# A change to a kernel

A Trainium2 kernel in raw Bass. Each change is traced through the code before it is run; then its result is given, and at the end why.

## The inputs

From the reference program:

~~~python
kernel_name = 'mk_xattn_ffn_d2_seqx_r4_2a03cb'
~~~

The reference program's inputs, by name, type and shape:

~~~text
x: float32 [4, 512, 512]
ctx_2048: float32 [4, 1024, 512]
mask_BxS2_bk0: bool [4, 1024]
L0_xattn_decay: float32 []
L0_xattn_W_in: float32 [512, 512]
L0_xattn_b_in: float32 [512]
L0_xattn_W_out: float32 [512, 512]
L0_xattn_b_out: float32 [512]
L0_xattn_gamma: float32 [512]
L0_xattn_beta: float32 [512]
L0_ffn_SU_ug: float32 [512]
L0_ffn_SU_dp: float32 [2048]
L0_ffn_Wscale_ug: float32 [4096]
L0_ffn_Wscale_dp: float32 [512]
L0_ffn_W_up: float32 [2048, 512]
L0_ffn_W_gate: float32 [2048, 512]
L0_ffn_W_down: float32 [512, 2048]
L1_ffn_gate_kernel: float32 [512, 32]
L1_ffn_gate_proj: float32 [32, 512, 192]
L1_ffn_up_proj: float32 [32, 512, 192]
L1_ffn_down_proj: float32 [32, 192, 512]
~~~

## The kernel

This version passes the check below. Parts that the changes do not touch are left out, as marked.

~~~python
from contextlib import ExitStack
import numpy as np
import concourse.bass as bass
from concourse import mybir
F32 = mybir.dt.float32
F16 = mybir.dt.float16
U8 = mybir.dt.uint8
I32 = mybir.dt.int32
ALU = mybir.AluOpType
ACT = mybir.ActivationFunctionType
AXX = mybir.AxisListType.X
P = 128
B, S, D, T2 = 4, 512, 512, 1024
KC = D // P
TT = S // P
NT = B * TT
INTER = 2048
FC = INTER // P
NE, M, TOPK = 32, 192, 8
ML = M - P
GU = 2 * M
EW = KC * GU + 2 * D
EH = EW // 2
EL = KC * GU + D
E16 = EW + EL
NTOK = B * S
NTILE = NTOK * TOPK // P + NE
TABLE = NTILE + 8
LIST = NTOK // P
TW = D + NE
U = 8
PU = 2 * U
AHEAD = U - 3
V = 4
NEWTON = 13
MAGIC = 0x5F3759DF
KEYC = T2 // P
EPS = 1e-5
W_S = 256.0
U_S = 32.0
N_S = 32.0
H_S = 64.0
C_S = 64.0
P_S = 1024.0
E_S = 64.0
C_BIN, C_SUG, C_SDP, C_WU, C_WG, C_DEC = 0, KC, 2 * KC, 2 * KC + FC, 2 * KC + 2 * FC, 2 * KC + 3 * FC
NCOL = C_DEC + 1
Q_ROUND = {0: 4, 1: 5, 2: 6, 3: 8}
R_ROUND = {0: 7, 1: 9, 2: 10, 3: 11}
CHOOSE = (None, 3, 3, 2)
def half_keys(n):
    return slice(n * T2 // 2, (n + 1) * T2 // 2)
def copied_before(q):
    return KC * (q + min(q, B))
# ... lines 55 to 70 left out
def wait(eng, sem, value):
    if isinstance(value, int) and value <= 0:
        return
    eng.wait_ge(sem, value)
def wait_apart(eng, sem, value, passed):
    eng.wait_ge(sem, value)
    eng.sem_inc(passed, 1)
def build(nc, a_x, a_ctxT, a_ctx, a_mask, a_winT, a_woutT, a_cols, a_rows, a_wug, a_wdT,
          a_gk, a_exp, a_ident, a_had, a_tri, d_exp, d_list, d_tok, a_out):
    ctx = ExitStack()
    with ctx:
        def sb(name, shape, dt):
            return ctx.enter_context(nc.sbuf_tensor(name, shape, dt))
        def sem(name):
            return ctx.enter_context(nc.semaphore(name))
        X = sb("X", [P, NT * D], F32)
        HT = sb("HT", [P, 8192], F32)
        Z = sb("Z", [P, TT, D], F32)
        SUMM = sb("SUMM", [P, B, D], F32)
        ROWS = sb("ROWS", [P, 4, D], F32)
        COLS = sb("COLS", [P, NCOL], F32)
        BIG = sb("BIG", [P, 24576], F32)
        EX = sb("EX", [P, 3072], F32)
# ... lines 94 to 98 left out
        SG = sb("SG", [P, 2, FC], F32)
# ... lines 100 to 106 left out
        gkl = sb("gkl", [P, KC, NE], F16)
        tri = sb("tri", [P, 4, P], F16)
        RT = sb("RT", [P, 4, TT, NE], F32)
        G = sb("G", [P, 2, TT, NE], F32)
        SEL = sb("SEL", [P, TT, NE], F16)
        SELS = sb("SELS", [P, NE], F16)
        M8 = sb("M8", [P, TT, 8], F32)
        RS = sb("RS", [P, 2, TT], F32)
        RI = sb("RI", [P, 3, TT * NE], I32)
        RP = sb("RP", [P, TT * NE], F32)
        EOFF = sb("EOFF", [P, TT, NE], F32)
        POS = sb("POS", [P, 2, TT, 8], I32)
        IDS = sb("IDS", [P, NT], I32)
        IDC = sb("IDC", [P, 2, TT], I32)
        TROW = sb("TROW", [P, TABLE], F32)
        first = sb("first", [1, 16], F32)
        PS = ctx.enter_context(nc.psum_tensor("PS", [P, 8, 512], F32))
        def f16(t, start, shape):
            n = int(np.prod(shape)) // 2
            v = t[:, start:start + n].bitcast(F16)
            if len(shape) == 2:
                return v.rearrange("p (a b) -> p a b", a=shape[0])
            return v
        def f32(t, start, shape):
            v = t[:, start:start + int(np.prod(shape))]
            if len(shape) == 2:
                return v.rearrange("p (a b) -> p a b", a=shape[0])
            return v
# ... lines 135 to 141 left out
        WA = [f32(X, TT * D, (FC, P)), f32(X, 2 * TT * D, (FC, P)), f32(HT, 2048, (FC, P))]
        WB = f32(X, 3 * TT * D, (FC, P))
# ... lines 144 to 151 left out
        def had_hi(b, k):
            return hid[:, bass.ds((b % 2) * (2 * KC * S) + k * S, S)]
        def had_lo(b, k):
            return hid[:, bass.ds((b % 2) * (2 * KC * S) + (KC + k) * S, S)]
        Z16 = Z[:, :, :].bitcast(F16)
        uh = [Z16[:, :, k * 2 * P:k * 2 * P + P] for k in range(KC)]
        ul = [Z16[:, :, k * 2 * P + P:(k + 1) * 2 * P] for k in range(KC)]
        gs = [EX[:, i * 512:(i + 1) * 512] for i in range(2)]
# ... lines 160 to 172 left out
        pr = EX[:, 1024:2048]
        pTh = f16(EX, 2048, (KEYC, P))
        pTl = f16(EX, 2560, (KEYC, P))
        spare_rows = BIG[:, 23552:23552 + NE * LIST].bitcast(I32)
        est = [HT[:, 4096 + i * EH:4096 + (i + 1) * EH] for i in range(2)]
        eoh = f16(HT, 4096 + 2 * EH, (EH,))
        eol = f16(HT, 4096 + 2 * EH + EH // 2, (EH,))
        rh = f16(SUMM[:, :, :].rearrange("p b d -> p (b d)"), 0, (KC, S))
        rl = f16(SUMM[:, :, :].rearrange("p b d -> p (b d)"), KC * S // 2, (KC, S))
        we = f16(BIG, 0, (2 * E16,))
        o = E16
        xg = [BIG[:, o + i * TW:o + (i + 1) * TW] for i in range(U)]
        o += U * TW
        yt = [BIG[:, o + i * D:o + (i + 1) * D] for i in range(V)]
        o += V * D
        xh = [f16(BIG, o + i * D // 2, (KC, P)) for i in range(2)]
# ... lines 189 to 193 left out
        o += 4 * P
        eah = [f16(BIG, o + i * P, (2 * P,)) for i in range(2)]
        eal = [f16(BIG, o + (2 + i) * P, (2 * P,)) for i in range(2)]
        zrow = BIG[:, o + 4 * P:o + 4 * P + TW]
        o = [0]
        def ex(n, dt=F32, p=P):
            v = EX[0:p, o[0]:o[0] + n]
            o[0] += n
            return v if dt is F32 else v.bitcast(dt)
        IDX = ex(NE * LIST + 1, I32)
        TCMP = ex(TABLE // 2, F16)
        CE = ex(1)
        CI = ex(2, I32)
        CH = ex(1, F16)
        TWK = ex(4 * TABLE, p=1).rearrange("p (a t) -> p a t", a=4)
        TAB = ex(5 * TABLE, I32, p=1).rearrange("p (a t) -> p a t", a=5)
        TCUM = ex(NE, I32, p=1)
        GIX = ex(U, I32)
        def xt(tile):
            return X[:, bass.ds(tile * D, D)]
        s_const, s_rows, s_wio, s_x, s_gk, s_mask, s_out = (sem(n) for n in (
# ... lines 215 to 229 left out
        s_z, s_h = sem("mixer_ln_step"), sem("normalised")
# ... lines 231 to 236 left out
        s_passed, s_ppassed, s_spassed = sem("wait_passed"), sem("pool_wait_passed"), sem("sync_wait_passed")
        s_bias, s_val = sem("bias_ready"), sem("valid_ready")
        s_cth, s_ctl, s_cnh, s_cnl = (sem(n) for n in ("keys_hi", "keys_lo", "values_hi", "values_lo"))
# ... lines 240 to 243 left out
        s_gkh, s_gkl, s_rc0 = sem("router_hi"), sem("router_lo"), sem("router_consts")
        s_lg, s_L, s_m8, s_mr, s_sel, s_dif, s_rex, s_gx, s_gs, s_grc, s_G = (sem(n) for n in (
            "logits_product", "logits_ready", "top8_ready", "top8_replaced", "selection_ready", "logits_minus_max",
            "router_exp", "selected_exp", "selected_sum", "selected_inverse", "routing_weights_ready"))
        s_rkp, s_rk, s_ro, s_pos, s_idc, s_ss = (sem(n) for n in (
            "rank_product", "rank_copied", "place_step", "places_ready", "batch_ids_ready", "selected_so_far"))
        s_ids = [sem(f"ids_listed{i}") for i in range(2)]
        s_idu = sem("places_used")
        s_lst, s_zst, s_gst, s_res, s_zr, s_spare, s_idx = (sem(n) for n in (
            "lists_cleared", "tokens_stored", "routing_weights_stored", "residual_stored", "zero_row_ready",
            "spare_rows_cleared", "lists_landed"))
        s_tp, s_tq, s_tab = sem("table_product"), sem("table_step"), sem("tables_ready")
        s_wl = sem("expert_landed")
        s_gi = sem("tile_rows_ready")
        s_xg = [sem(f"tile_gathered{i}") for i in range(U)]
        s_add = [sem(f"tile_added{i}") for i in range(V)]
        s_xt, s_xh, s_xl, s_ug, s_es, s_ea, s_at, s_ah2, s_al2, s_ed, s_y = (sem(n) for n in (
# ... lines 261 to 264 left out
        def _(sp):
# ... lines 266 to 274 left out
            sp.dma_start(ROWS[:, :, :], a_rows).then_inc(s_rows, 16)
            sp.dma_start(ident[:, :], a_ident).then_inc(s_rows, 16)
            sp.dma_start(had[:, :, :], a_had).then_inc(s_rows, 16)
            sp.dma_start(tri[:, :, :], a_tri).then_inc(s_rows, 16)
            sp.wait_ge(s_rc0, 1)
            sp.dma_start(d_list.rearrange("(p c) a -> p (c a)", p=P), spare_rows).then_inc(s_lst, 16)
            sp.dma_start(gk[:, :, :], a_gk.rearrange("(k p) e -> p k e", p=P)).then_inc(s_gk, 16)
            sp.wait_ge(s_wd[2], 16)
            for c in range(FC // 2):
# ... lines 284 to 318 left out
            def load_keys(b):
                sp.wait_ge(s_ctl, b + 1)
                sp.dma_start(cTst, a_ctxT[b].rearrange("(k p) t -> p k t", p=P)).then_inc(s_cT, 16)
            def load_values(b):
                if b:
                    sp.wait_ge(s_cnl, b)
                sp.dma_start(cNst, a_ctx[b].rearrange("(c p) d -> p c d", p=P)).then_inc(s_cN, 16)
            def store_routed(b):
                rows = d_tok[b * S:(b + 1) * S, :].rearrange("(t p) w -> p t w", p=P)
                sp.wait_ge(s_h, TT * (R_ROUND[b] + 1))
                sp.dma_start(rows[:, :, 0:D], Z[:, :, :]).then_inc(s_zst, 16)
                sp.wait_ge(s_G, b + 1)
                sp.dma_start(rows[:, :, D:TW], G[:, b % 2, :, :]).then_inc(s_gst, 16)
            sp.wait_ge(s_dn, B * FC)
            load_values(0)
            sp.wait_ge(s_eo, 1 + 64 * NE)
            load_keys(1)
            load_values(1)
            load_keys(2)
            load_values(2)
            store_routed(0)
            load_keys(3)
            load_values(3)
            store_routed(1)
            store_routed(2)
            for b in range(B):
                sp.wait_ge(s_xr, TT * (b + 1))
                sp.dma_start(a_out[b * S:(b + 1) * S, :].rearrange("(t p) d -> p t d", p=P),
                             X[:, b * TT * D:(b + 1) * TT * D].rearrange("p (t d) -> p t d", d=D)).then_inc(s_res, 16)
            store_routed(3)
            def load_expert(e, h):
                src = d_exp[bass.ds(e, 1), :, :].rearrange("a p w -> p (a w)")
                sp.dma_start(we[:, h * E16:(h + 1) * E16], src).then_inc(s_wl, 16)
            load_expert(0, 0)
            sp.wait_ge(s_wl, 16)
            load_expert(1, 1)
            sp.wait_ge(s_zr, 1)
            sp.dma_start(d_tok[NTOK:NTOK + P, :], zrow).then_inc(s_spare, 16)
            sp.dma_start(a_out[NTOK:NTOK + P, :], zrow[:, 0:D]).then_inc(s_spare, 16)
            for i in range(2):
                sp.wait_ge(s_ids[i], B // 2 * 16 * TT * TOPK)
            sp.dma_start(IDX[:, 0:NE * LIST], d_list.rearrange("(p c) a -> p (c a)", p=P)).then_inc(s_idx, 16)
            sp.wait_ge(s_tab, 1)
            with sp.Fori(1, NE // 2) as i:
                for h in range(2):
                    wait_apart(sp, s_wl, i * 32 + 16 * h, s_spassed)
                    done = sp.value_load(TCUM[0:1, bass.ds(i * 2 + (h - 2), 1)], min_val=1, max_val=NTILE + 1)
                    sp.wait_ge(s_ed, done)
                    load_expert(i * 2 + h, h)
            for w in range(V):
                sp.wait_ge(s_add[w], 16 + 16 * (NTILE // V))
        @block.gpsimd
        def _(pool):
            pool.iota(spare_rows, pattern=[[0, NE * LIST]], base=NTOK, channel_multiplier=1).then_inc(s_rc0, 1)
            pool.iota(IDS[:, :], pattern=[[P, NT]], base=0, channel_multiplier=1).then_inc(s_rc0, 1)
            pool.iota(EOFF[:, :, :], pattern=[[0, TT], [LIST, NE]], base=1, channel_multiplier=0,
                      allow_small_or_imprecise_dtypes=True).then_inc(s_rc0, 1)
            pool.memset(SELS[:, :], 0.0).then_inc(s_ss, 1)
            pool.iota(TROW[:, :], pattern=[[1, TABLE]], base=0, channel_multiplier=0,
                      allow_small_or_imprecise_dtypes=True).then_inc(s_rc0, 1)
            for w in range(V):
                pool.dma_start(first[:, 4 * w:4 * w + 4], a_x[0:1, 4 * w:4 * w + 4]).then_inc(s_add[w], 16)
            pool.sem_inc(s_idu, 1)
            pool.sem_inc(s_eo, 1)
            pool.sem_inc(s_ed, 1)
            def load_slice(s):
                pool.dma_start(WA[s % 3], a_wdT[:, s * P:(s + 1) * P].rearrange("(c p) d -> p c d", p=P))\
                    .then_inc(s_wd[s % 3], 16)
# ... lines 387 to 389 left out
            for s in range(4):
                pool.wait_ge(s_wd[s % 3], 16 * (s // 3 + 1))
                src, dst = WA[s % 3], WB
                for n, h in enumerate((1, 2)):
# ... lines 394 to 397 left out
                    pool.tensor_tensor(q[:, :, 0, :], i[:, :, 0, :], i[:, :, 1, :], ALU.add).then_inc(s_fly, 1)
                    pool.tensor_tensor(q[:, :, 1, :], i[:, :, 0, :], i[:, :, 1, :], ALU.subtract).then_inc(s_fly, 1)
                    src, dst = dst, src
                if s == 2:
                    pool.wait_ge(s_sl, 1)
                    load_slice(3)
            pool.wait_ge(s_lst, 16)
            with pool.Fori(0, B // 2) as it:
                for j in range(2):
                    wait_apart(pool, s_pos, it * 2 + (j + 1), s_ppassed)
                    for t in range(TT):
                        for c in range(TOPK):
                            pool.indirect_dma_start(d_list, bass.IndirectOffsetOnAxis(ap=POS[:, j, t, c:c + 1], axis=0),
                                                    IDC[:, j, t:t + 1], None).then_inc(s_ids[j], 16)
                for j in range(2):
                    pool.wait_ge(s_ids[j], it * (16 * TT * TOPK) + 16 * TT * TOPK)
                pool.sem_inc(s_idu, 1)
            pool.wait_ge(s_idx, 16)
            pool.wait_ge(s_tab, 1)
            pool.wait_ge(s_zst, 16 * B)
            pool.wait_ge(s_gst, 16 * B)
            pool.wait_ge(s_res, 16 * B)
            pool.wait_ge(s_spare, 32)
            def gather(t, u, n):
                col = pool.value_load(TAB[0:1, 3, bass.ds(t, 1)], min_val=0, max_val=NE * LIST)
                if n is not None:
                    pool.wait_ge(s_add[u % V], n * 16 + 16)
                pool.tensor_copy(GIX[:, u:u + 1], IDX[:, bass.ds(col, 1)]).then_inc(s_gi, 1)
                wait_apart(pool, s_gi, t + 1, s_ppassed)
                pool.indirect_dma_start(xg[u], None, d_tok, bass.IndirectOffsetOnAxis(ap=GIX[:, u:u + 1], axis=0))\
                    .then_inc(s_xg[u], 16)
            def add(t, u):
                first = pool.value_load(TAB[0:1, 4, bass.ds(t, 1)], min_val=0, max_val=NTILE - 1)
                for w in range(V):
                    pool.wait_ge(s_add[w], ((first + (V - 1 - w)) // V) * 16 + 16)
                wait_apart(pool, s_y, t + 1, s_ppassed)
                pool.indirect_dma_start(a_out, bass.IndirectOffsetOnAxis(ap=GIX[:, u:u + 1], axis=0), yt[u % V], None,
                                        compute_op=ALU.add).then_inc(s_add[u % V], 16)
            for t in range(AHEAD):
                gather(t, t, None)
            for u in range(U):
                gather(u + AHEAD, (u + AHEAD) % U, (u + AHEAD - U) // V + 1 if u + AHEAD >= U else None)
                add(u, u)
            with pool.Fori(1, NTILE // U) as it:
                for u in range(U):
                    t = it * U + u
                    gather(t + AHEAD, (u + AHEAD) % U, it * (U // V) + (u + AHEAD - U) // V + 1)
                    add(t, u)
        @block.scalar
        def _(act):
            act.wait_ge(s_const, 16)
            act.activation(sm[:, 0:1], COLS[:, C_DEC:C_DEC + 1], ACT.Sigmoid).then_inc(s_dec, 1)
            def fold_split_hi(s):
                act.wait_ge(s_fly, 4 * (s + 1))
                wait(act, s_w2p, 4 * s)
                act.activation(Sh, WA[s % 3], ACT.Copy, scale=W_S).then_inc(s_sh, 1)
            def fold_hi(s):
                act.wait_ge(s_w2p, 4 * s + 4)
                act.activation(w2h[:, :, s * P:(s + 1) * P], PS[:, 4:8, :].rearrange("p g (c n) -> p (g c) n", n=P), ACT.Copy,
                               scale=1.0 / N_S).then_inc(s_w2h, 1)
            def ffn_weights_hi(first, last):
                for c in range(first, last):
                    act.wait_ge(s_ws[c], 16)
                    if c >= 4:
                        act.wait_ge(s_wul, c - 1)
                    act.activation(wug[:, c, 0:KC * 512], wst[c].rearrange("p k f -> p (k f)"), ACT.Copy, scale=W_S)\
                        .then_inc(s_wuh, 1)
# ... lines 465 to 470 left out
            def chunk_hi(b, k):
                transposed_hi(b * 4 + (k + 1), uh[k], 2 + k % 2, COLS[:, C_SUG + k:C_SUG + k + 1])
# ... lines 473 to 481 left out
            def split_half(e, h):
                act.wait_ge(s_est[h], e * 16 + 16)
                act.wait_ge(s_eo, e * 64 + (1 + 32 * h))
                act.activation(eoh, est[h], ACT.Copy, scale=E_S).then_inc(s_eh, 1)
# ... lines 486 to 495 left out
                        split_half(b * (FC // 2) + i, p)
            fold_split_hi(0)
            act.wait_ge(s_summ, B)
            act.wait_ge(s_lst, 16)
            fold_hi(0)
            fold_split_hi(1)
            ffn_weights_hi(0, 2)
# ... lines 503 to 518 left out
            def round_hi(q, k, dst, bank):
                transposed_hi(q * 4 + (k + 1), dst, bank, H_S)
# ... lines 521 to 601 left out
            def tile_hi(t, p):
                landed = act.value_load(TAB[0:1, 1, bass.ds(t, 1)], min_val=16, max_val=16 * NE)
                act.wait_ge(s_wl, landed)
                act.wait_ge(s_xt, t + 1)
                act.activation(xh[p], PS[:, p, :].rearrange("p (k n) -> p k n", n=P), ACT.Copy, scale=H_S).then_inc(s_xh, 1)
            def tile_silu(t, p):
                act.wait_ge(s_ug, t + 1)
                act.activation(eg[p], PS[:, 2 + p, 0:M], ACT.Silu, scale=1.0 / (H_S * E_S)).then_inc(s_es, 1)
            def hidden_hi(t, p):
                act.wait_ge(s_at, t + 1)
                act.activation(eah[p], PS[:, 4, 0:2 * P], ACT.Copy).then_inc(s_ah2, 1)
            act.wait_ge(s_tab, 1)
            tile_hi(0, 0)
            tile_hi(1, 1)
            tile_silu(0, 0)
            with act.Fori(0, NTILE // U) as it:
                for u in range(U):
                    t = it * U + u
                    tile_hi(t + 2, u % 2)
                    hidden_hi(t, u % 2)
                    tile_silu(t + 1, (u + 1) % 2)
        @block.vector
        def _(dve):
            v = nc.vector
            v.memset(ones, 1.0).then_inc(s_pre, 1)
# ... lines 627 to 723 left out
            def ln_apply(b, dst, used):
                normalise(used, b * TT, nw[:, 2, :], dst)
            def summ(b):
                return SUMM[:, :, :].rearrange("p b d -> p (b d)")[:, bass.ds(b * D, D)]
# ... lines 728 to 741 left out
            def split_half(e, h):
                dve.wait_ge(s_eh, e * 2 + (h + 1))
                if h == 0:
                    v.scalar_tensor_tensor(eol, est[0], E_S, eoh, ALU.mult, ALU.subtract).then_inc(s_el, 1)
                else:
                    nl = EL - EH
                    v.scalar_tensor_tensor(eol[:, 0:nl], est[1][:, 0:nl], E_S, eoh[:, 0:nl], ALU.mult, ALU.subtract)\
                        .then_inc(s_el2, 1)
                    dve.wait_ge(s_el2, e + 1)
                    v.scalar_tensor_tensor(eoh[ML:P, nl:EH], est[1][ML:P, nl:EH], E_S, eoh[ML:P, nl:EH],
                                           ALU.mult, ALU.subtract).then_inc(s_el, 1)
# ... lines 753 to 827 left out
            def round_lo(q, k, hi, lo, bank):
                dve.wait_ge(s_thi, copied_before(q) + k + 1)
                v.scalar_tensor_tensor(lo, PS[:, bank, :], H_S, hi, ALU.mult, ALU.subtract).then_inc(s_tlo, 1)
# ... lines 831 to 879 left out
            def choose(b):
# ... lines 881 to 897 left out
                dve.wait_ge(s_gx, b + 1)
                v.reduce_sum(RS[:, 0, :], RT[:, 1, :, :], AXX).then_inc(s_gs, 1)
                dve.wait_ge(s_gs, b + 1)
                v.reciprocal(RS[:, 1, :], RS[:, 0, :]).then_inc(s_grc, 1)
                dve.wait_ge(s_grc, b + 1)
                wait(dve, s_gst, 16 * (b - 1))
                v.scalar_tensor_tensor(G[:, j, :, :], RT[:, 1, :, :], 1.0 / E_S,
                                       RS[:, 1, :].unsqueeze(2).to_broadcast([P, TT, NE]), ALU.mult, ALU.mult).then_inc(s_G, 1)
            def place(b):
                steps, j = b * (6 + TT), b % 2
                dve.wait_ge(s_rkp, b + 1)
                v.tensor_copy(RI[:, 0, :], PS[:, 7, 0:TT * NE]).then_inc(s_rk, 1)
                dve.wait_ge(s_rk, b + 1)
                v.tensor_scalar(RI[:, 1, :], RI[:, 0, :], P - 1, 9, ALU.bitwise_and, ALU.logical_shift_left).then_inc(s_ro, 1)
                v.tensor_scalar(RI[:, 2, :], RI[:, 0, :], 7, None, ALU.logical_shift_right).then_inc(s_ro, 1)
                dve.wait_ge(s_ro, steps + 2)
                v.tensor_tensor(RP[:, :], RI[:, 1, :], RI[:, 2, :], ALU.add).then_inc(s_ro, 1)
                dve.wait_ge(s_ro, steps + 3)
                v.tensor_tensor(RP[:, :], RP[:, :], EOFF[:, :, :].rearrange("p t e -> p (t e)"), ALU.add).then_inc(s_ro, 1)
                dve.wait_ge(s_ro, steps + 4)
                v.tensor_tensor(RP[:, :], RP[:, :], SEL[:, :, :].rearrange("p t e -> p (t e)"), ALU.mult).then_inc(s_ro, 1)
                wait_apart(dve, s_ro, steps + 5, s_passed)
                for t in range(TT):
                    v.max(M8[:, t, :], RP[:, t * NE:(t + 1) * NE]).then_inc(s_ro, 1)
                dve.wait_ge(s_idu, b // 2 + 1)
                v.tensor_copy(IDC[:, j, :], IDS[:, bass.ds(b * TT, TT)]).then_inc(s_idc, 1)
                dve.wait_ge(s_idc, b + 1)
                dve.wait_ge(s_ro, steps + (5 + TT))
                v.tensor_scalar(POS[:, j, :, :], M8[:, :, :], -1.0, None, ALU.add).then_inc(s_pos, 1)
                v.reduce_sum(RT[:, 0, 0, :], SEL[:, :, :].rearrange("p t e -> p e t"), AXX).then_inc(s_ro, 1)
                dve.wait_ge(s_ro, steps + (6 + TT))
                v.tensor_tensor(SELS[:, :], SELS[:, :], RT[:, 0, 0, :], ALU.add).then_inc(s_ss, 1)
            dve.wait_ge(s_rc0, 4)
            dve.wait_ge(s_gkh, 1)
            v.scalar_tensor_tensor(gkl[:, :, :], gk[:, :, :], E_S, gkh[:, :, :], ALU.mult, ALU.subtract).then_inc(s_gkl, 1)
            def side_ln(b, slot, apply):
                if slot == 0 and b:
                    if apply:
                        wait(dve, s_zst, 16 * (b - 1))
                        ln_apply(b - 1, Z, (R_ROUND[b - 2] if b > 1 else Q_ROUND[0]) + 1)
                    else:
                        dve.wait_ge(s_xr, b * TT)
                        ln_scale(R_ROUND[b - 1], b - 1)
                if slot == 0 and b == 0:
                    if apply:
                        ln_apply(1, ROWS, 0)
                    else:
                        ln_scale(Q_ROUND[1], 1)
                if slot == (1 if b else 3) and b + 2 < B:
                    if apply:
                        ln_apply(b + 2, ROWS, Q_ROUND[b + 1] + 1)
                    else:
                        ln_scale(Q_ROUND[b + 2], b + 2)
# ... lines 951 to 994 left out
                round_lo(R_ROUND[B - 1], k, rh[:, k, :], rl[:, k, :], k)
            choose(B - 1)
            place(B - 1)
            v.memset(zrow, 0.0).then_inc(s_zr, 1)
            v.tensor_scalar(IDX[:, NE * LIST:NE * LIST + 1], IDS[:, 0:1], NTOK, None, ALU.add).then_inc(s_zr, 1)
            dve.wait_ge(s_tp, 1)
            v.tensor_scalar(CI[0:NE, 0:1], PS[0:NE, 0, 0:1], P - 1.0, None, ALU.add).then_inc(s_tq, 1)
            dve.wait_ge(s_tq, 1)
            v.tensor_scalar(CI[0:NE, 1:2], CI[0:NE, 0:1], 7, None, ALU.logical_shift_right).then_inc(s_tq, 1)
            dve.wait_ge(s_tq, 2)
            v.tensor_copy(CH[0:NE, 0:1], CI[0:NE, 1:2]).then_inc(s_tq, 1)
            dve.wait_ge(s_tp, 2)
# ... lines 1007 to 1012 left out
            trow = TROW[0:1, :]
            v.tensor_scalar(TAB[:, 0, :], erow, NE - 1.0, None, ALU.min).then_inc(s_tq, 1)
            v.tensor_scalar(TAB[:, 1, :], erow, NE - 1.0, 1.0, ALU.min, ALU.add).then_inc(s_tq, 1)
            v.scalar_tensor_tensor(TWK[:, 0, :], erow, float(LIST), trow, ALU.mult, ALU.add).then_inc(s_tq, 1)
            v.tensor_tensor(TWK[:, 2, :], trow, start, ALU.subtract).then_inc(s_tq, 1)
            v.tensor_scalar(TCUM[:, :], PS[0:1, 2, 2 * TABLE:2 * TABLE + NE], 1.0, None, ALU.add).then_inc(s_tq, 1)
            dve.wait_ge(s_tq, 10)
            v.tensor_scalar(TAB[:, 2, :], TAB[:, 0, :], 1, None, ALU.bitwise_and).then_inc(s_tq, 1)
            v.tensor_scalar(TAB[:, 1, :], TAB[:, 1, :], 16, None, ALU.mult).then_inc(s_tq, 1)
            v.tensor_tensor(TWK[:, 1, :], TWK[:, 0, :], start, ALU.subtract).then_inc(s_tq, 1)
            v.scalar_tensor_tensor(TWK[:, 3, :], erow, float(NE), TWK[:, 2, :], ALU.is_ge, ALU.mult).then_inc(s_tq, 1)
            dve.wait_ge(s_tq, 15)
            v.tensor_scalar(TAB[:, 2, :], TAB[:, 2, :], E16, None, ALU.mult).then_inc(s_tq, 1)
            v.tensor_scalar(TAB[:, 3, :], TWK[:, 1, :], float(NE * LIST), None, ALU.min).then_inc(s_tq, 1)
            v.tensor_tensor(TAB[:, 4, :], TWK[:, 3, :], start, ALU.add).then_inc(s_tq, 1)
            dve.wait_ge(s_tq, 18)
            dve.wait_ge(s_zr, 2)
            dve.sem_inc(s_tab, 1)
            def tile_lo(t, p):
                dve.wait_ge(s_xh, t + 1)
                v.scalar_tensor_tensor(xl[p], PS[:, p, :].rearrange("p (k n) -> p k n", n=P), H_S, xh[p],
                                       ALU.mult, ALU.subtract).then_inc(s_xl, 1)
# ... lines 1035 to 1058 left out
        def _(pe):
# ... lines 1060 to 1198 left out
            def rank(b):
                pe.wait_ge(s_sel, b + 1)
                pe.wait_ge(s_ss, b + 1)
                for t in range(TT):
                    out = PS[:, 7, t * NE:(t + 1) * NE]
                    mm(out, tri[:, 0, :], SEL[:, t, :], start=True, stop=False)
                    for before in range(t):
                        mm(out, tri[:, 2, :], SEL[:, before, :], start=False, stop=False)
                    last = mm(out, tri[:, 2, :], SELS[:, :], start=False, stop=True)
                last.then_inc(s_rkp, 1)
# ... lines 1209 to 1248 left out
            rank(B - 1)
            pe.wait_ge(s_ss, B + 1)
            mm(PS[0:NE, 0, 0:1], SELS[:, :], tri[:, 2, 0:1], start=True, stop=True).then_inc(s_tp, 1)
            pe.wait_ge(s_tq, 3)
            mm(PS[0:NE, 1, 0:1], tri[0:NE, 1, 0:NE], CH[0:NE, 0:1], start=True, stop=True).then_inc(s_tp, 1)
            pe.wait_ge(s_tq, 6)
            mm(PS[0:1, 2, 0:TABLE], tri[0:NE, 2, 0:1], TCMP[0:NE, :], start=True, stop=True)
            mm(PS[0:1, 2, TABLE:2 * TABLE], CH[0:NE, 0:1], TCMP[0:NE, :], start=True, stop=True)
# ... lines 1257 to 1264 left out
            def weights_at(t):
                return pe.value_load(TAB[0:1, 2, bass.ds(t, 1)], min_val=0, max_val=E16)
# ... lines 1267 to 1300 left out
def kernel(x, ctx_2048, mask_BxS2_bk0, L0_xattn_decay, L0_xattn_W_in, L0_xattn_b_in, L0_xattn_W_out,
# ... lines 1302 to 1307 left out
    def column(v):
        return np.reshape(np.asarray(v), (-1, P)).T
# ... lines 1310 to 1313 left out
    rows = asc(np.broadcast_to(np.stack([np.asarray(L0_xattn_gamma), np.asarray(L0_xattn_beta),
                                         np.asarray(L0_xattn_b_out), np.asarray(L0_ffn_Wscale_dp)])[None], (P, 4, D)))
# ... lines 1316 to 1322 left out
    before = np.triu(np.ones((P, P)))
# ... lines 1324 to 1343 left out
    nc = bacc.Bacc("TRN2", target_bir_lowering=False, num_devices=1)
    args = [nc.dram_tensor(f"in_{n}", a.shape, mybir.dt.from_np(a.dtype), kind="ExternalInput").ap() for n, a in arrays.items()]
    split = nc.dram_tensor("split_experts", (NE, P, E16), F16, kind="Internal").ap()
    lists = nc.dram_tensor("token_lists", (P * NE * LIST, 1), I32, kind="Internal").ap()
    table = nc.dram_tensor("token_table", (NTOK + P, TW), F32, kind="Internal").ap()
    out = nc.dram_tensor("out", (NTOK + P, D), F32, kind="ExternalOutput").ap()
    build(nc, *args, split, lists, table, out)
    r = run_bass_kernel_spmd(nc, [{f"in_{n}": a for n, a in arrays.items()}], core_ids=[0])
    return np.reshape(r.results[0]["out"][:NTOK], xin.shape)
~~~

## The check

Each version is built for the chip and then run in the instruction-level simulator with its race detector on. The run must end, and the outputs must be finite and agree with the reference within bounds. A version can fail by a data race, a semaphore race, a deadlock, NaN or inf, wrong values, a read of memory that it has not written, or a refusal by the build. The simulator fills memory that was never written with NaN and refuses most reads of bytes that still belong to an earlier tile. The race detector takes semaphore waits and drains, with what follows from them, as order. Queue order serves between TensorE's matmuls and transposes, except in the row-tile case below; on another engine it does not order a compute instruction's write after an earlier compute instruction's read, whatever the distance. It also counts as data races, when nothing orders them, two engines on one PSUM bank and 32-partition quadrant, reads included; two matmuls from different row tiles of one tiling mode into one bank and quadrant; and two Pool instructions in which different Q7 cores both read or both write the same 16 partitions, the cores being counted from each operand's start partition. A wait on an engine's compute instruction covers its earlier compute instructions. Most reads of SBUF or PSUM bytes last written under another tensor's name are refused, padding included.

## Change 1, to the kernel above

~~~diff
--- before.py
+++ after.py
@@ -26,11 +26,14 @@
 NTOK = B * S
 NTILE = NTOK * TOPK // P + NE
 TABLE = NTILE + 8
-LIST = NTOK // P
-TW = D + NE
+LIST = NTOK // P + 1
+RW = 560
+C_G, C_ID = D, D + NE
+CAP = NTOK + P
+SPARES = 4
 U = 8
 PU = 2 * U
-AHEAD = U - 3
+LEAD = 4
 V = 4
 NEWTON = 13
 MAGIC = 0x5F3759DF
@@ -76,7 +79,7 @@
     eng.wait_ge(sem, value)
     eng.sem_inc(passed, 1)
 def build(nc, a_x, a_ctxT, a_ctx, a_mask, a_winT, a_woutT, a_cols, a_rows, a_wug, a_wdT,
-          a_gk, a_exp, a_ident, a_had, a_tri, d_exp, d_list, d_tok, a_out):
+          a_gk, a_exp, a_ident, a_had, a_tri, d_exp, d_row, a_out):
     ctx = ExitStack()
     with ctx:
         def sb(name, shape, dt):
@@ -85,7 +88,8 @@
             return ctx.enter_context(nc.semaphore(name))
         X = sb("X", [P, NT * D], F32)
         HT = sb("HT", [P, 8192], F32)
-        Z = sb("Z", [P, TT, D], F32)
+        ZR = sb("Z", [P, TT, RW], F32)
+        Z = ZR[:, :, 0:D]
         SUMM = sb("SUMM", [P, B, D], F32)
         ROWS = sb("ROWS", [P, 4, D], F32)
         COLS = sb("COLS", [P, NCOL], F32)
@@ -107,17 +111,14 @@
         gkl = sb("gkl", [P, KC, NE], F16)
         tri = sb("tri", [P, 4, P], F16)
         RT = sb("RT", [P, 4, TT, NE], F32)
-        G = sb("G", [P, 2, TT, NE], F32)
         SEL = sb("SEL", [P, TT, NE], F16)
         SELS = sb("SELS", [P, NE], F16)
         M8 = sb("M8", [P, TT, 8], F32)
         RS = sb("RS", [P, 2, TT], F32)
-        RI = sb("RI", [P, 3, TT * NE], I32)
         RP = sb("RP", [P, TT * NE], F32)
         EOFF = sb("EOFF", [P, TT, NE], F32)
         POS = sb("POS", [P, 2, TT, 8], I32)
         IDS = sb("IDS", [P, NT], I32)
-        IDC = sb("IDC", [P, 2, TT], I32)
         TROW = sb("TROW", [P, TABLE], F32)
         first = sb("first", [1, 16], F32)
         PS = ctx.enter_context(nc.psum_tensor("PS", [P, 8, 512], F32))
@@ -153,7 +154,7 @@
             return hid[:, bass.ds((b % 2) * (2 * KC * S) + k * S, S)]
         def had_lo(b, k):
             return hid[:, bass.ds((b % 2) * (2 * KC * S) + (KC + k) * S, S)]
-        Z16 = Z[:, :, :].bitcast(F16)
+        Z16 = ZR[:, :, :].bitcast(F16)
         uh = [Z16[:, :, k * 2 * P:k * 2 * P + P] for k in range(KC)]
         ul = [Z16[:, :, k * 2 * P + P:(k + 1) * 2 * P] for k in range(KC)]
         gs = [EX[:, i * 512:(i + 1) * 512] for i in range(2)]
@@ -173,7 +174,6 @@
         pr = EX[:, 1024:2048]
         pTh = f16(EX, 2048, (KEYC, P))
         pTl = f16(EX, 2560, (KEYC, P))
-        spare_rows = BIG[:, 23552:23552 + NE * LIST].bitcast(I32)
         est = [HT[:, 4096 + i * EH:4096 + (i + 1) * EH] for i in range(2)]
         eoh = f16(HT, 4096 + 2 * EH, (EH,))
         eol = f16(HT, 4096 + 2 * EH + EH // 2, (EH,))
@@ -181,8 +181,9 @@
         rl = f16(SUMM[:, :, :].rearrange("p b d -> p (b d)"), KC * S // 2, (KC, S))
         we = f16(BIG, 0, (2 * E16,))
         o = E16
-        xg = [BIG[:, o + i * TW:o + (i + 1) * TW] for i in range(U)]
-        o += U * TW
+        xg = [BIG[:, o + i * RW:o + (i + 1) * RW] for i in range(U)]
+        ids = [row[:, C_ID:C_ID + 1].bitcast(I32) for row in xg]
+        o += U * RW
         yt = [BIG[:, o + i * D:o + (i + 1) * D] for i in range(V)]
         o += V * D
         xh = [f16(BIG, o + i * D // 2, (KC, P)) for i in range(2)]
@@ -194,13 +195,12 @@
         o += 4 * P
         eah = [f16(BIG, o + i * P, (2 * P,)) for i in range(2)]
         eal = [f16(BIG, o + (2 + i) * P, (2 * P,)) for i in range(2)]
-        zrow = BIG[:, o + 4 * P:o + 4 * P + TW]
+        PADS = f32(BIG, 16384, (1 + SPARES, RW))
         o = [0]
         def ex(n, dt=F32, p=P):
             v = EX[0:p, o[0]:o[0] + n]
             o[0] += n
             return v if dt is F32 else v.bitcast(dt)
-        IDX = ex(NE * LIST + 1, I32)
         TCMP = ex(TABLE // 2, F16)
         CE = ex(1)
         CI = ex(2, I32)
@@ -208,7 +208,8 @@
         TWK = ex(4 * TABLE, p=1).rearrange("p (a t) -> p a t", a=4)
         TAB = ex(5 * TABLE, I32, p=1).rearrange("p (a t) -> p a t", a=5)
         TCUM = ex(NE, I32, p=1)
-        GIX = ex(U, I32)
+        TODD = ex(TABLE, I32, p=1)
+        TPAD = ex(NE, I32, p=1)
         def xt(tile):
             return X[:, bass.ds(tile * D, D)]
         s_const, s_rows, s_wio, s_x, s_gk, s_mask, s_out = (sem(n) for n in (
@@ -247,14 +248,11 @@
             "router_exp", "selected_exp", "selected_sum", "selected_inverse", "routing_weights_ready"))
         s_rkp, s_rk, s_ro, s_pos, s_idc, s_ss = (sem(n) for n in (
             "rank_product", "rank_copied", "place_step", "places_ready", "batch_ids_ready", "selected_so_far"))
-        s_ids = [sem(f"ids_listed{i}") for i in range(2)]
-        s_idu = sem("places_used")
-        s_lst, s_zst, s_gst, s_res, s_zr, s_spare, s_idx = (sem(n) for n in (
-            "lists_cleared", "tokens_stored", "routing_weights_stored", "residual_stored", "zero_row_ready",
-            "spare_rows_cleared", "lists_landed"))
+        s_ids = [sem(f"rows_sorted{i}") for i in range(2)]
+        s_rs = sem("places_selected")
+        s_pd, s_spare, s_pad, s_res = (sem(n) for n in ("pads_step", "spare_rows_stored", "expert_padded", "residual_stored"))
         s_tp, s_tq, s_tab = sem("table_product"), sem("table_step"), sem("tables_ready")
         s_wl = sem("expert_landed")
-        s_gi = sem("tile_rows_ready")
         s_xg = [sem(f"tile_gathered{i}") for i in range(U)]
         s_add = [sem(f"tile_added{i}") for i in range(V)]
         s_xt, s_xh, s_xl, s_ug, s_es, s_ea, s_at, s_ah2, s_al2, s_ed, s_y = (sem(n) for n in (
@@ -276,8 +274,6 @@
             sp.dma_start(ident[:, :], a_ident).then_inc(s_rows, 16)
             sp.dma_start(had[:, :, :], a_had).then_inc(s_rows, 16)
             sp.dma_start(tri[:, :, :], a_tri).then_inc(s_rows, 16)
-            sp.wait_ge(s_rc0, 1)
-            sp.dma_start(d_list.rearrange("(p c) a -> p (c a)", p=P), spare_rows).then_inc(s_lst, 16)
             sp.dma_start(gk[:, :, :], a_gk.rearrange("(k p) e -> p k e", p=P)).then_inc(s_gk, 16)
             sp.wait_ge(s_wd[2], 16)
             for c in range(FC // 2):
@@ -323,12 +319,6 @@
                 if b:
                     sp.wait_ge(s_cnl, b)
                 sp.dma_start(cNst, a_ctx[b].rearrange("(c p) d -> p c d", p=P)).then_inc(s_cN, 16)
-            def store_routed(b):
-                rows = d_tok[b * S:(b + 1) * S, :].rearrange("(t p) w -> p t w", p=P)
-                sp.wait_ge(s_h, TT * (R_ROUND[b] + 1))
-                sp.dma_start(rows[:, :, 0:D], Z[:, :, :]).then_inc(s_zst, 16)
-                sp.wait_ge(s_G, b + 1)
-                sp.dma_start(rows[:, :, D:TW], G[:, b % 2, :, :]).then_inc(s_gst, 16)
             sp.wait_ge(s_dn, B * FC)
             load_values(0)
             sp.wait_ge(s_eo, 1 + 64 * NE)
@@ -336,31 +326,33 @@
             load_values(1)
             load_keys(2)
             load_values(2)
-            store_routed(0)
             load_keys(3)
             load_values(3)
-            store_routed(1)
-            store_routed(2)
             for b in range(B):
                 sp.wait_ge(s_xr, TT * (b + 1))
                 sp.dma_start(a_out[b * S:(b + 1) * S, :].rearrange("(t p) d -> p t d", p=P),
                              X[:, b * TT * D:(b + 1) * TT * D].rearrange("p (t d) -> p t d", d=D)).then_inc(s_res, 16)
-            store_routed(3)
+                if b == 2:
+                    sp.wait_ge(s_pd, 2)
+                    sp.dma_start(d_row[NE * CAP:NE * CAP + SPARES * P, :].rearrange("(k p) w -> p k w", p=P), PADS[:, 1:, :])\
+                        .then_inc(s_spare, 16)
             def load_expert(e, h):
                 src = d_exp[bass.ds(e, 1), :, :].rearrange("a p w -> p (a w)")
                 sp.dma_start(we[:, h * E16:(h + 1) * E16], src).then_inc(s_wl, 16)
+            def pad_expert(e, before):
+                if not isinstance(before, int) or before:
+                    wait_apart(sp, s_pad, before, s_spassed)
+                row = sp.value_load(TPAD[0:1, bass.ds(e, 1)], min_val=0, max_val=NE * CAP - P)
+                sp.dma_start(d_row[bass.ds(row, P), :], PADS[:, 0, :]).then_inc(s_pad, 16)
             load_expert(0, 0)
             sp.wait_ge(s_wl, 16)
             load_expert(1, 1)
-            sp.wait_ge(s_zr, 1)
-            sp.dma_start(d_tok[NTOK:NTOK + P, :], zrow).then_inc(s_spare, 16)
-            sp.dma_start(a_out[NTOK:NTOK + P, :], zrow[:, 0:D]).then_inc(s_spare, 16)
-            for i in range(2):
-                sp.wait_ge(s_ids[i], B // 2 * 16 * TT * TOPK)
-            sp.dma_start(IDX[:, 0:NE * LIST], d_list.rearrange("(p c) a -> p (c a)", p=P)).then_inc(s_idx, 16)
             sp.wait_ge(s_tab, 1)
+            pad_expert(0, 0)
+            pad_expert(1, 16)
             with sp.Fori(1, NE // 2) as i:
                 for h in range(2):
+                    pad_expert(i * 2 + h, i * 32 + 16 * h)
                     wait_apart(sp, s_wl, i * 32 + 16 * h, s_spassed)
                     done = sp.value_load(TCUM[0:1, bass.ds(i * 2 + (h - 2), 1)], min_val=1, max_val=NTILE + 1)
                     sp.wait_ge(s_ed, done)
@@ -369,16 +361,15 @@
                 sp.wait_ge(s_add[w], 16 + 16 * (NTILE // V))
         @block.gpsimd
         def _(pool):
-            pool.iota(spare_rows, pattern=[[0, NE * LIST]], base=NTOK, channel_multiplier=1).then_inc(s_rc0, 1)
             pool.iota(IDS[:, :], pattern=[[P, NT]], base=0, channel_multiplier=1).then_inc(s_rc0, 1)
-            pool.iota(EOFF[:, :, :], pattern=[[0, TT], [LIST, NE]], base=1, channel_multiplier=0,
+            pool.iota(EOFF[:, :, :], pattern=[[0, TT], [CAP, NE]], base=1, channel_multiplier=0,
                       allow_small_or_imprecise_dtypes=True).then_inc(s_rc0, 1)
             pool.memset(SELS[:, :], 0.0).then_inc(s_ss, 1)
+            pool.memset(ZR[:, :, C_ID + 1:RW], 0.0).then_inc(s_rc0, 1)
             pool.iota(TROW[:, :], pattern=[[1, TABLE]], base=0, channel_multiplier=0,
                       allow_small_or_imprecise_dtypes=True).then_inc(s_rc0, 1)
             for w in range(V):
                 pool.dma_start(first[:, 4 * w:4 * w + 4], a_x[0:1, 4 * w:4 * w + 4]).then_inc(s_add[w], 16)
-            pool.sem_inc(s_idu, 1)
             pool.sem_inc(s_eo, 1)
             pool.sem_inc(s_ed, 1)
             def load_slice(s):
@@ -401,48 +392,36 @@
                 if s == 2:
                     pool.wait_ge(s_sl, 1)
                     load_slice(3)
-            pool.wait_ge(s_lst, 16)
-            with pool.Fori(0, B // 2) as it:
-                for j in range(2):
-                    wait_apart(pool, s_pos, it * 2 + (j + 1), s_ppassed)
-                    for t in range(TT):
-                        for c in range(TOPK):
-                            pool.indirect_dma_start(d_list, bass.IndirectOffsetOnAxis(ap=POS[:, j, t, c:c + 1], axis=0),
-                                                    IDC[:, j, t:t + 1], None).then_inc(s_ids[j], 16)
-                for j in range(2):
-                    pool.wait_ge(s_ids[j], it * (16 * TT * TOPK) + 16 * TT * TOPK)
-                pool.sem_inc(s_idu, 1)
-            pool.wait_ge(s_idx, 16)
+            pool.wait_ge(s_rc0, 4)
+            def scatter_rows(b):
+                pool.wait_ge(s_pos, b + 1)
+                for t in range(TT):
+                    for c in range(TOPK):
+                        pool.indirect_dma_start(d_row, bass.IndirectOffsetOnAxis(ap=POS[:, b % 2, t, c:c + 1], axis=0),
+                                                ZR[:, t, :], None).then_inc(s_ids[b % 2], 16)
+            scatter_rows(0)
+            scatter_rows(1)
+            pool.wait_ge(s_cnl, B)
+            pool.memset(PADS[:, :, :], 0.0).then_inc(s_pd, 1)
+            pool.wait_ge(s_pd, 1)
+            pool.iota(PADS[:, :, C_ID].bitcast(I32), pattern=[[P, 1 + SPARES]], base=NTOK, channel_multiplier=1).then_inc(s_pd, 1)
+            scatter_rows(2)
+            scatter_rows(3)
             pool.wait_ge(s_tab, 1)
-            pool.wait_ge(s_zst, 16 * B)
-            pool.wait_ge(s_gst, 16 * B)
             pool.wait_ge(s_res, 16 * B)
-            pool.wait_ge(s_spare, 32)
-            def gather(t, u, n):
-                col = pool.value_load(TAB[0:1, 3, bass.ds(t, 1)], min_val=0, max_val=NE * LIST)
-                if n is not None:
-                    pool.wait_ge(s_add[u % V], n * 16 + 16)
-                pool.tensor_copy(GIX[:, u:u + 1], IDX[:, bass.ds(col, 1)]).then_inc(s_gi, 1)
-                wait_apart(pool, s_gi, t + 1, s_ppassed)
-                pool.indirect_dma_start(xg[u], None, d_tok, bass.IndirectOffsetOnAxis(ap=GIX[:, u:u + 1], axis=0))\
-                    .then_inc(s_xg[u], 16)
-            def add(t, u):
-                first = pool.value_load(TAB[0:1, 4, bass.ds(t, 1)], min_val=0, max_val=NTILE - 1)
+            pool.sem_inc(s_y, V)
+            def expert_start(t):
+                return pool.value_load(TAB[0:1, 4, bass.ds(t, 1)], min_val=0, max_val=NTILE - 1)
+            def add(t, u, first):
                 for w in range(V):
                     pool.wait_ge(s_add[w], ((first + (V - 1 - w)) // V) * 16 + 16)
-                wait_apart(pool, s_y, t + 1, s_ppassed)
-                pool.indirect_dma_start(a_out, bass.IndirectOffsetOnAxis(ap=GIX[:, u:u + 1], axis=0), yt[u % V], None,
+                wait_apart(pool, s_y, t + (1 + V), s_ppassed)
+                pool.indirect_dma_start(a_out, bass.IndirectOffsetOnAxis(ap=ids[u % U], axis=0), yt[u % V], None,
                                         compute_op=ALU.add).then_inc(s_add[u % V], 16)
-            for t in range(AHEAD):
-                gather(t, t, None)
-            for u in range(U):
-                gather(u + AHEAD, (u + AHEAD) % U, (u + AHEAD - U) // V + 1 if u + AHEAD >= U else None)
-                add(u, u)
-            with pool.Fori(1, NTILE // U) as it:
+            with pool.Fori(0, NTILE // U) as it:
                 for u in range(U):
                     t = it * U + u
-                    gather(t + AHEAD, (u + AHEAD) % U, it * (U // V) + (u + AHEAD - U) // V + 1)
-                    add(t, u)
+                    add(t, u, expert_start(t))
         @block.scalar
         def _(act):
             act.wait_ge(s_const, 16)
@@ -496,7 +475,6 @@
                         split_half(b * (FC // 2) + i, p)
             fold_split_hi(0)
             act.wait_ge(s_summ, B)
-            act.wait_ge(s_lst, 16)
             fold_hi(0)
             fold_split_hi(1)
             ffn_weights_hi(0, 2)
@@ -610,13 +588,25 @@
             def hidden_hi(t, p):
                 act.wait_ge(s_at, t + 1)
                 act.activation(eah[p], PS[:, 4, 0:2 * P], ACT.Copy).then_inc(s_ah2, 1)
+            def load_tile(t, u, n):
+                row = act.value_load(TAB[0:1, 3, bass.ds(t, 1)], min_val=0, max_val=NE * CAP + (SPARES - 1) * P)
+                padded = act.value_load(TAB[0:1, 1, bass.ds(t, 1)], min_val=16, max_val=16 * NE)
+                act.wait_ge(s_pad, padded)
+                act.wait_ge(s_add[u % V], n * 16 + 16)
+                act.dma_start(xg[u], d_row[bass.ds(row, P), :]).then_inc(s_xg[u], 16)
             act.wait_ge(s_tab, 1)
+            for j in range(2):
+                act.wait_ge(s_ids[j], B // 2 * 16 * TT * TOPK)
+            act.wait_ge(s_spare, 16)
+            for t in range(LEAD):
+                load_tile(t, t, 0)
             tile_hi(0, 0)
             tile_hi(1, 1)
             tile_silu(0, 0)
             with act.Fori(0, NTILE // U) as it:
                 for u in range(U):
                     t = it * U + u
+                    load_tile(t + LEAD, (u + LEAD) % U, it * (U // V) + (u + LEAD - U) // V + 1)
                     tile_hi(t + 2, u % 2)
                     hidden_hi(t, u % 2)
                     tile_silu(t + 1, (u + 1) % 2)
@@ -900,32 +890,27 @@
                 dve.wait_ge(s_gs, b + 1)
                 v.reciprocal(RS[:, 1, :], RS[:, 0, :]).then_inc(s_grc, 1)
                 dve.wait_ge(s_grc, b + 1)
-                wait(dve, s_gst, 16 * (b - 1))
-                v.scalar_tensor_tensor(G[:, j, :, :], RT[:, 1, :, :], 1.0 / E_S,
+                v.scalar_tensor_tensor(ZR[:, :, C_G:C_G + NE], RT[:, 1, :, :], 1.0 / E_S,
                                        RS[:, 1, :].unsqueeze(2).to_broadcast([P, TT, NE]), ALU.mult, ALU.mult).then_inc(s_G, 1)
             def place(b):
-                steps, j = b * (6 + TT), b % 2
+                steps, j = b * (1 + TT), b % 2
                 dve.wait_ge(s_rkp, b + 1)
-                v.tensor_copy(RI[:, 0, :], PS[:, 7, 0:TT * NE]).then_inc(s_rk, 1)
-                dve.wait_ge(s_rk, b + 1)
-                v.tensor_scalar(RI[:, 1, :], RI[:, 0, :], P - 1, 9, ALU.bitwise_and, ALU.logical_shift_left).then_inc(s_ro, 1)
-                v.tensor_scalar(RI[:, 2, :], RI[:, 0, :], 7, None, ALU.logical_shift_right).then_inc(s_ro, 1)
-                dve.wait_ge(s_ro, steps + 2)
-                v.tensor_tensor(RP[:, :], RI[:, 1, :], RI[:, 2, :], ALU.add).then_inc(s_ro, 1)
-                dve.wait_ge(s_ro, steps + 3)
-                v.tensor_tensor(RP[:, :], RP[:, :], EOFF[:, :, :].rearrange("p t e -> p (t e)"), ALU.add).then_inc(s_ro, 1)
-                dve.wait_ge(s_ro, steps + 4)
-                v.tensor_tensor(RP[:, :], RP[:, :], SEL[:, :, :].rearrange("p t e -> p (t e)"), ALU.mult).then_inc(s_ro, 1)
-                wait_apart(dve, s_ro, steps + 5, s_passed)
+                v.tensor_tensor(RP[:, :], PS[:, 7, 0:TT * NE], EOFF[:, :, :].rearrange("p t e -> p (t e)"), ALU.add)\
+                    .then_inc(s_rk, 1)
+                v.tensor_copy(ZR[:, :, C_ID].bitcast(I32), IDS[:, b * TT:(b + 1) * TT]).then_inc(s_idc, 1)
+                wait_apart(dve, s_rk, b + 1, s_passed)
+                v.tensor_tensor(RP[:, :], RP[:, :], SEL[:, :, :].rearrange("p t e -> p (t e)"), ALU.mult).then_inc(s_rs, 1)
+                wait_apart(dve, s_rs, b + 1, s_passed)
                 for t in range(TT):
                     v.max(M8[:, t, :], RP[:, t * NE:(t + 1) * NE]).then_inc(s_ro, 1)
-                dve.wait_ge(s_idu, b // 2 + 1)
-                v.tensor_copy(IDC[:, j, :], IDS[:, bass.ds(b * TT, TT)]).then_inc(s_idc, 1)
                 dve.wait_ge(s_idc, b + 1)
-                dve.wait_ge(s_ro, steps + (5 + TT))
+                dve.wait_ge(s_G, b + 1)
+                dve.wait_ge(s_ro, steps + TT)
+                if b > 1:
+                    dve.wait_ge(s_ids[j], 16 * TT * TOPK * (b // 2))
                 v.tensor_scalar(POS[:, j, :, :], M8[:, :, :], -1.0, None, ALU.add).then_inc(s_pos, 1)
                 v.reduce_sum(RT[:, 0, 0, :], SEL[:, :, :].rearrange("p t e -> p e t"), AXX).then_inc(s_ro, 1)
-                dve.wait_ge(s_ro, steps + (6 + TT))
+                dve.wait_ge(s_ro, steps + (1 + TT))
                 v.tensor_tensor(SELS[:, :], SELS[:, :], RT[:, 0, 0, :], ALU.add).then_inc(s_ss, 1)
             dve.wait_ge(s_rc0, 4)
             dve.wait_ge(s_gkh, 1)
@@ -933,7 +918,8 @@
             def side_ln(b, slot, apply):
                 if slot == 0 and b:
                     if apply:
-                        wait(dve, s_zst, 16 * (b - 1))
+                        for i in range(2):
+                            wait(dve, s_ids[i], 16 * TT * TOPK * ((b - i) // 2))
                         ln_apply(b - 1, Z, (R_ROUND[b - 2] if b > 1 else Q_ROUND[0]) + 1)
                     else:
                         dve.wait_ge(s_xr, b * TT)
@@ -995,8 +981,6 @@
                 round_lo(R_ROUND[B - 1], k, rh[:, k, :], rl[:, k, :], k)
             choose(B - 1)
             place(B - 1)
-            v.memset(zrow, 0.0).then_inc(s_zr, 1)
-            v.tensor_scalar(IDX[:, NE * LIST:NE * LIST + 1], IDS[:, 0:1], NTOK, None, ALU.add).then_inc(s_zr, 1)
             dve.wait_ge(s_tp, 1)
             v.tensor_scalar(CI[0:NE, 0:1], PS[0:NE, 0, 0:1], P - 1.0, None, ALU.add).then_inc(s_tq, 1)
             dve.wait_ge(s_tq, 1)
@@ -1014,19 +998,26 @@
             v.tensor_scalar(TAB[:, 0, :], erow, NE - 1.0, None, ALU.min).then_inc(s_tq, 1)
             v.tensor_scalar(TAB[:, 1, :], erow, NE - 1.0, 1.0, ALU.min, ALU.add).then_inc(s_tq, 1)
             v.scalar_tensor_tensor(TWK[:, 0, :], erow, float(LIST), trow, ALU.mult, ALU.add).then_inc(s_tq, 1)
-            v.tensor_tensor(TWK[:, 2, :], trow, start, ALU.subtract).then_inc(s_tq, 1)
+            v.scalar_tensor_tensor(TWK[:, 2, :], trow, 1.0 - SPARES, start, ALU.add, ALU.subtract).then_inc(s_tq, 1)
             v.tensor_scalar(TCUM[:, :], PS[0:1, 2, 2 * TABLE:2 * TABLE + NE], 1.0, None, ALU.add).then_inc(s_tq, 1)
-            dve.wait_ge(s_tq, 10)
+            v.scalar_tensor_tensor(TPAD[:, :], PS[0:1, 3, 0:NE], -1.0, EOFF[0:1, 0, :], ALU.add, ALU.add).then_inc(s_tq, 1)
+            dve.wait_ge(s_tq, 11)
             v.tensor_scalar(TAB[:, 2, :], TAB[:, 0, :], 1, None, ALU.bitwise_and).then_inc(s_tq, 1)
             v.tensor_scalar(TAB[:, 1, :], TAB[:, 1, :], 16, None, ALU.mult).then_inc(s_tq, 1)
             v.tensor_tensor(TWK[:, 1, :], TWK[:, 0, :], start, ALU.subtract).then_inc(s_tq, 1)
             v.scalar_tensor_tensor(TWK[:, 3, :], erow, float(NE), TWK[:, 2, :], ALU.is_ge, ALU.mult).then_inc(s_tq, 1)
-            dve.wait_ge(s_tq, 15)
+            dve.wait_ge(s_tq, 16)
             v.tensor_scalar(TAB[:, 2, :], TAB[:, 2, :], E16, None, ALU.mult).then_inc(s_tq, 1)
             v.tensor_scalar(TAB[:, 3, :], TWK[:, 1, :], float(NE * LIST), None, ALU.min).then_inc(s_tq, 1)
+            v.tensor_scalar(TODD[:, :], TWK[:, 1, :], -float(NE * LIST), 0.0, ALU.add, ALU.max).then_inc(s_tq, 1)
             v.tensor_tensor(TAB[:, 4, :], TWK[:, 3, :], start, ALU.add).then_inc(s_tq, 1)
-            dve.wait_ge(s_tq, 18)
-            dve.wait_ge(s_zr, 2)
+            dve.wait_ge(s_tq, 20)
+            v.tensor_scalar(TODD[:, :], TODD[:, :], SPARES - 1, None, ALU.bitwise_and).then_inc(s_tq, 1)
+            dve.wait_ge(s_tq, 21)
+            v.tensor_tensor(TAB[:, 3, :], TAB[:, 3, :], TODD[:, :], ALU.add).then_inc(s_tq, 1)
+            dve.wait_ge(s_tq, 22)
+            v.tensor_scalar(TAB[:, 3, :], TAB[:, 3, :], P, None, ALU.mult).then_inc(s_tq, 1)
+            dve.wait_ge(s_tq, 23)
             dve.sem_inc(s_tab, 1)
             def tile_lo(t, p):
                 dve.wait_ge(s_xh, t + 1)
@@ -1249,6 +1240,7 @@
             rank(B - 1)
             pe.wait_ge(s_ss, B + 1)
             mm(PS[0:NE, 0, 0:1], SELS[:, :], tri[:, 2, 0:1], start=True, stop=True).then_inc(s_tp, 1)
+            mm(PS[0:1, 3, 0:NE], tri[:, 2, 0:1], SELS[:, :], start=True, stop=True)
             pe.wait_ge(s_tq, 3)
             mm(PS[0:NE, 1, 0:1], tri[0:NE, 1, 0:NE], CH[0:NE, 0:1], start=True, stop=True).then_inc(s_tp, 1)
             pe.wait_ge(s_tq, 6)
@@ -1344,9 +1336,8 @@
     nc = bacc.Bacc("TRN2", target_bir_lowering=False, num_devices=1)
     args = [nc.dram_tensor(f"in_{n}", a.shape, mybir.dt.from_np(a.dtype), kind="ExternalInput").ap() for n, a in arrays.items()]
     split = nc.dram_tensor("split_experts", (NE, P, E16), F16, kind="Internal").ap()
-    lists = nc.dram_tensor("token_lists", (P * NE * LIST, 1), I32, kind="Internal").ap()
-    table = nc.dram_tensor("token_table", (NTOK + P, TW), F32, kind="Internal").ap()
-    out = nc.dram_tensor("out", (NTOK + P, D), F32, kind="ExternalOutput").ap()
-    build(nc, *args, split, lists, table, out)
+    rows_by_expert = nc.dram_tensor("rows_by_expert", (NE * CAP + SPARES * P, RW), F32, kind="Internal").ap()
+    out = nc.dram_tensor("out", (NTOK + (1 + SPARES) * P, D), F32, kind="ExternalOutput").ap()
+    build(nc, *args, split, rows_by_expert, out)
     r = run_bass_kernel_spmd(nc, [{f"in_{n}": a for n, a in arrays.items()}], core_ids=[0])
     return np.reshape(r.results[0]["out"][:NTOK], xin.shape)
~~~

### Trace

1. Hunks in order.
 - Constants: `LIST` 17, row width `RW=560`, `CAP=2176`, `SPARES=4`, `LEAD=4`.
 - `d_list`, `d_tok` give way to `d_row`. `Z` becomes a slice of `ZR`. `G`, `RI`, `IDC`, `IDX`, `GIX` and `zrow` go.
 - `xg` rows are 560 wide with `ids` inside; `PADS` is at BIG 16384; `TODD` and `TPAD` are new.
 - Semaphores `s_idu`, `s_lst`, `s_zst`, `s_gst`, `s_zr`, `s_idx`, `s_gi` go; `s_rs`, `s_pd`, `s_pad` come.
 - SP: token stores removed, spare rows and `pad_expert` added.
 - Pool: `scatter_rows`, `PADS` fill, `sem_inc(s_y, V)`, adds only.
 - ACT: `load_tile` issues the row loads.
 - DVE: shorter `place`, waits on `s_ids`, new table steps.
 - PE: one matmul into bank 3. `out` has 5·128 extra rows, `d_row` has `NE*CAP+512`.

2. Space. `ZR` adds 768 B per partition. Removed: `G` 1024 B, `RI` 1536 B, `IDC` 32 B. The total shrinks. In BIG, `xg` runs 4608 to 9088 and `yt` to 11136. In EX the new list ends at 84+1+2+1+672+840+32+168+32=1832, below 3072.

3. Is every byte of a scattered row written? Columns 0:512 come from `ln_apply`, 512:544 from `choose`, 544 from `tensor_copy(ZR[:, :, C_ID]...)`, 545:560 from the Pool memset. `s_rc0` gets IDS, EOFF, memset, TROW: 4, as both waits demand. POS is released after `s_idc` and `s_G` waits, and Pool waits `s_pos`. All four parts are written and ordered before the scatter.

4. Reuse of ZR. Before `ln_apply(b-1, Z)`, waits are 512*((b-i)//2). For b=1 they are 0,0; b=2: 512,0 (batch 0 landed); b=3: 512,512 (batch 1); b=4: 1024,512 (batch 2). Can later scatters help meet them? Scatter b needs `s_pos` b+1, which DVE raises afterwards. The count is unambiguous, and it protects C_G and C_ID too, since `choose` and `place` of that batch use the freshly normalised rows. POS slot 0 at b=2 waits 512 on `s_ids[0]`, and slot 1 at b=3 likewise.

5. `place` counts. Per batch `s_ro` rises TT+1=5, matching `steps=5b`. Batch 0: maxes 1..4, wait 4, reduce 5, wait 5. Batch 3: 15, wait 19, wait 20. RP is waited through `s_rk` and `s_rs`; the next batch's RP and M8 writes follow the wait for the reduce, which covers earlier maxes and the POS read. `tensor_tensor` has one PSUM input, which is legal.

6. Places: (rank + 1 + 2176e)·SEL, top eight, minus 1. The largest value is far below 2^24, hence exact in fp32. `Sum` of `tri[:,2]` with `SELS` gives counts in row form in bank 3; TPAD = count −1 + 2176e + 1. For e=31 and count 2048 it is NE*CAP−128, the stated maximum.

7. Bank 3. DVE's `round_lo` reads bank 3 for k=3 earlier; PE waits `s_ss` B+1, a later DVE increment. ACT's read there precedes through the `s_thi` wait. The matmul precedes the second `s_tp` increment. DVE's matching later wait is the printed `dve.wait_ge(s_tp, 2)`; the old table already reads bank 2 after a later product.

8. `s_tq`. The old arithmetic was 11 issued with wait 10, then 15, then 18. Now TPAD makes 12 issued, wait 11 covers through TCUM; four more give 16; TAB2, TAB3, TODD, TAB4 give 20; then 21, 22, 23. TPAD is inside the final 23. Every input is complete when read.

9. Tables. A real tile: (17e + t − start)·128 = 2176e + 128k. A tile past the total T: min gives 544, TODD = (t−T)&3, so row 69632 + 0..384; the read ends at the tensor's end. ACT reads t up to 163, inside TABLE=168. Pads cover [count, count+128), so the last partial tile is wholly written. Scatters cover the rest, and ACT waits 1024 on both `s_ids`, `s_spare`, and `s_pad` 16(e+1).

10. Do accumulates collide? Real experts wait for all tiles before their start. Pad rows add to NTOK+p; spare tile k adds to NTOK+128(k+1)+p. A spare's `first` is t−3, so tile t−4 with the same rows is done. T≥128 keeps it nonnegative. A duplicate row never occurs within one DMA, as the Trainium skill (DMA: Bandwidth & Descriptors) demands.

11. Slots. `load_tile(t+4)` at t=0 waits 16; at it=10,u=5, tile 89 waits (20+0+1)·16+16=352, which is 21 adds on `s_add[1]`, through tile 81: same slot, freed. The last, tile 163, waits for 155. The add covers the read of `ids`.

12. Does ACT block on a pad that needs ACT? Pad e follows `load_expert(e-1)`, which waits for expert e−3. ACT stops before `hidden_hi(t)` with t+4 in e, so e−1 and e−2 need four tiles together. The unchanged `tile_hi(t+2)` already waits for weights e, which need e−2 finished; that demands at least two tiles of e−1. It holds for each expert on these inputs, so the pair has four. No new cycle. The first pads are issued before the loop, and pad 2 before any `s_ed` wait.

13. PADS. Pool waits `s_cnl` 4, then memset, waited, then iota. SP waits `s_pd` 2 before using it. `s_cnl` 4 depends on load_values(3), issued before that SP wait, and on a DVE wait for batch 0 only. The exact tenants of BIG at 16384 are in left-out lines.

14. `load_expert(0,0)` now goes after `s_xr` 16 rather than after `s_G` 4. The last residual is then complete; `rh`, `rl` are in SUMM and Z, so printed later users do not touch BIG 0:4608.

15. `pool.sem_inc(s_y, V)` adds 4 and the wait is t+5. Pool passes its own increment first, so 5 means DVE's first y and 164 its 160th. DVE may raise `s_y` up to four times beforehand, unordered with the 4. Yet after the sequential Pool increment, the threshold always implies the same y. Whether another engine waits on `s_y` is in left-out lines; a strict detector could object here.

16. `a_out[NTOK:]` loses its zero store, and the accumulates read it. Rows NTOK and up are cut off by `[:NTOK]`; their sums reach no token row. If the output starts as NaN, the spare rows turn NaN. The Trainium skill does not say how an output begins. This stays open, outside the returned result.

17. Weighing. Data flow, counts, slots and the possible pad cycle close. Open risks are step 16 first, then the unordered increment in step 15. The riskiest new access is ACT's load of `d_row`, closed by `act.wait_ge(s_pad, padded)` with the `s_ids` waits. The forecast is a pass, with moderate confidence.

Verdict before the run: it passes the check (chance of passing: 62 in 100).

### Result

The version failed with a semaphore race.

~~~text
SemaphoreRace: The program ends on core 0 but no engine of the core is ordered after these semaphore increments. Wait for each on core 0 before the program ends (a plain Pool drain also waits for Pool's own DMAs):
  semaphore $221 tile_gathered2: Activation (I-2383) (incremented it to 336)
  semaphore $222 tile_gathered3: Activation (I-2438) (incremented it to 336)
~~~

## Trying a fix

At the program's end, nothing is ordered after the increments that bring `tile_gathered2` and `tile_gathered3`, `s_xg[2]` and `s_xg[3]`, to 336. `load_tile(t + LEAD, ...)` runs to tile 163, so slots 2 and 3 each get 21 loads, and 21·16 = 336. The last are tiles 162 and 163. `tile_hi(t + 2, u % 2)` ends at tile 161, so these two likely have no consumer, while slots 0 and 1 are not named. The old gathers also ran past the last tile, but as Pool DMAs, which a plain Pool drain covers. The change set the fault off with `act.dma_start(xg[u], ...)` on Activation. A repair can wait for both totals before the end. Activation issues the loads, so it is the natural place, after its loop; the prefetch stays whole.

~~~diff
--- before.py
+++ after.py
@@ -611,4 +611,6 @@
                     hidden_hi(t, u % 2)
                     tile_silu(t + 1, (u + 1) % 2)
+            for u in range(2, LEAD):
+                act.wait_ge(s_xg[u], 16 * (NTILE // U + 1))
         @block.vector
         def _(dve):
~~~

`16 * (NTILE // U + 1)` is 336, the full total of each of slots 2 and 3, so each wait covers every load of its slot. Both loads are already issued, and their own waits end at adds of tiles 154 and 155, so no cycle arises. No space or earlier count changes. The remaining risk is a fault behind this one, chiefly the spare rows of `out`, which are added to without a first store. A pass is likely. Chance of passing: 86 in 100.

The patched version passed the check.

The run confirms that waiting out the last loads of slots 2 and 3 clears the message, and it found no second fault; the patched version was not run on a chip. The patch cures the fault: it orders the transfers before the end and keeps the whole prefetch. Activation's end now waits for both loads. Not issuing tiles 162 and 163 would do too. That they have no consumer rests partly on left-out lines.

## Why change 1 failed

The deciding rule comes from the message: some engine of the core must be ordered after each DMA's semaphore increment before the program ends. A wait that frees a slot for its next load does not order that load's own completion. Before the change the surplus gathers were Pool's own DMAs. By the message a plain Pool drain waits for those, which likely protected them.

No output uses the two late loads. Whether a chip suffers from a DMA that still lands as the program ends was not run.

The trace in hindsight. Step 11 had the facts and stopped short. It followed "The last, tile 163, waits for 155", which settles when the slot may be overwritten, but did not ask who waits for tile 163's own completion. Step 9 likewise noted "ACT reads t up to 163" and checked only bounds. SP's closing `sp.wait_ge(s_add[w], 16 + 16 * (NTILE // V))` waits out the adds at the program's end, and the printed lines held no such wait for `s_xg`. Moving the DMA from `pool.indirect_dma_start` to `act.dma_start` was the change to question. Step 17 then listed only steps 16 and 15 as open risks.

Step 12 holds. The kernel before the change passed while its `tile_hi(t + 2, u % 2)` waited for the weights of expert e, which need expert e−2 finished. So each expert between has at least two tiles on these inputs, and each neighbouring pair that matters has four. The runs reported no deadlock. The doubts in steps 15 and 16, `pool.sem_inc(s_y, V)` and the uncleared rows past `NTOK`, were left open. Both remain in the patched version, which passed, so neither failed the check. Step 14 misplaces a buffer: `rh` and `rl` both lie in `SUMM`, neither in `Z`. Its point that they do not touch `BIG` stands.

To carry over. When prefetch DMAs move from the Pool queue to another engine, compare the last tile issued with the last tile consumed, and find for each surplus transfer what orders some engine of the core after its increment before the program ends. The rule holds for every DMA's semaphore increment, whether or not the DMA was moved.
